# A change to a kernel

A Trainium2 kernel in Tile for eight cores. Each change is traced through the code before it is run; then its result is given, and at the end why.

## The inputs

From the reference program:

~~~python
kernel_name = 'mk_adj_resnorm_d1_adj_r2_1f7e69'
_drawn_inputs = setup_float32
def setup_float32(seed: int=0):
    np.random.seed(seed)
    _w = jnp.asarray
    def _rec_inputs():
        import jax
        import jax.numpy as jnp
        _gk = jax.random.key(0)
        x = -0.0001071 + 1.001 * jax.random.normal(jax.random.fold_in(_gk, 1), (8, 1500, 64), jnp.float32)
        _w = (1.0 + jnp.arange(1500, dtype=jnp.float32)) ** (-0.5)
        _w = _w / _w.mean()
        _pij = jnp.clip(0.0106667 * _w[:, None] * _w[None, :], 0.0, 1.0)
        _a = jax.random.uniform(jax.random.fold_in(_gk, 2), (8, 1500, 1500)) < _pij
        _af = _a.astype(jnp.float32)
        adj = _af
        return (x, adj)
    x, adj = _rec_inputs()
    def _L0_gnn_setup():
        import jax, jax.numpy as jnp
        import numpy as np
        B, N, F = (2, 1500, 64)
        H, OUT, ATT = (4, 16, 16)
        DENSITY = 0.01
        key = jax.random.key(0)
        ks = jax.random.split(key, 6)
        h = jax.random.normal(ks[0], (B, N, F), dtype=jnp.float32)
        a = (jax.random.uniform(ks[1], (B, N, N)) < DENSITY).astype(jnp.float32)
        glorot = lambda k, shape: jax.random.uniform(k, shape, jnp.float32, -1.0, 1.0) * jnp.sqrt(6.0 / (shape[-2] + shape[-1]))
        kernel = glorot(ks[2], (H, F, OUT))
        attention_kernel = glorot(ks[3], (H, F, ATT))
        attention_kernel_2 = glorot(ks[4], (H, F, ATT))
        bias = jax.random.normal(ks[5], (1, 1, H, OUT), dtype=jnp.float32) * 0.01
        return {'h': h, 'a': a, 'kernel': kernel, 'attention_kernel': attention_kernel, 'attention_kernel_2': attention_kernel_2, 'bias': bias}
    _L0_gnn_all = _L0_gnn_setup()
    _L0_gnn_in = {k: v for k, v in _L0_gnn_all.items() if k in ('kernel', 'attention_kernel', 'attention_kernel_2', 'bias')}
    del _L0_gnn_all
    return {'x': x, 'adj': adj, 'L0_gnn_kernel': _L0_gnn_in['kernel'], 'L0_gnn_attention_kernel': _L0_gnn_in['attention_kernel'], 'L0_gnn_attention_kernel_2': _L0_gnn_in['attention_kernel_2'], 'L0_gnn_bias': _L0_gnn_in['bias']}
def setup_float32(seed=0):
    import zlib
    import numpy as np
    out = dict(_drawn_inputs(seed))
    spreads = {}
    factors = {'L0_gnn_bias': 7.56}
    for name, (base, spread) in spreads.items():
        noise = np.random.default_rng([zlib.crc32(name.encode()), seed]).standard_normal(out[name].shape)
        drawn = base * np.exp(spread * noise) if base else spread * noise
        out[name] = jnp.asarray(drawn.astype(out[name].dtype))
    for name, factor in factors.items():
        out[name] = (out[name] * factor).astype(out[name].dtype)
    return out
def setup_inputs():
    return {k: jnp.asarray(v).astype(jnp.bfloat16) for k, v in setup_float32(0).items()}
~~~

## The kernel

This version passes the check below.

~~~python
import concourse.bass as bass
import concourse.tile as tile
from concourse import mybir
F32 = mybir.dt.float32
BF16 = mybir.dt.bfloat16
ACTF = mybir.ActivationFunctionType
OP = mybir.AluOpType
AX = mybir.AxisListType
ET = mybir.EngineType
N = 1500
NT = 12
CH = [(0, 464, 4), (464, 464, 4), (928, 444, 4), (1372, 128, 1)]
NC_ = len(CH)
MCH = [(0, 512), (512, 512), (1024, 476)]
MS = [min(128 * t, N - 128) for t in range(NT)]
PSC = 2.0 ** -11
ESC = 0.2 / PSC
def input_shard_spec():
    b = ("core_a", "core_b", "hbm")
    return {"x": (b, None, None), "adj": (b, None, None)}
def _units():
    return [(c, t, h) for c in range(NC_) for t in range(NT if c < 3 else NT // 4) for h in (0, 2, 1, 3)]
def kernel(tc, ins, outs):
    nc = tc.nc
    x, adj = ins["x"], ins["adj"]
    kern, k1, k2, bias = (ins["L0_gnn_kernel"], ins["L0_gnn_attention_kernel"],
                          ins["L0_gnn_attention_kernel_2"], ins["L0_gnn_bias"])
    out = outs[0]
    with (
        tc.sbuf_pool(name="const", bufs=1) as cp,
        tc.sbuf_pool(name="work", bufs=3) as wp,
        tc.sbuf_pool(name="fin", bufs=2) as fp,
        tc.psum_pool(name="zp", bufs=7) as zp,
        tc.psum_pool(name="ap", bufs=1) as ap_,
        tc.manual_schedule(engines={ET.PE, ET.Activation, ET.DVE}),
    ):
        xa = cp.tile([128, 3, 4, 64], BF16, name="xa")
        x3 = cp.tile([128, 1, 64], BF16, name="x3")
        xn = [xa[:, 0], xa[:, 1], xa[:, 2], x3[:]]
        ws = cp.tile([65, 4, 32], BF16, name="ws")
        wo = cp.tile([65, 4, 32], BF16, name="wo")
        wf = cp.tile([65, 4, 32], BF16, name="wf")
        nc.vector.memset(ws[:], 0.0)
        nc.vector.memset(wo[:], 0.0)
        nc.vector.memset(wf[:], 0.0)
        nc.sync.dma_start(out=xa[0:116, 0:2].rearrange("p c j f -> p c (j f)"),
                          in_=x[0, 0:928, :].rearrange("(c p j) f -> p c (j f)", c=2, j=4))
        nc.sync.dma_start(out=wo[0:64, :, 0:16], in_=k2[:, :, :].rearrange("h f d -> f h d"))
        nc.sync.dma_start(out=ws[0:64, :, 0:16], in_=k1[:, :, :].rearrange("h f d -> f h d"))
        nc.sync.dma_start(out=xa[0:111, 2], in_=x[0, 928:1372, :].rearrange("(p j) f -> p j f", j=4))
        nc.gpsimd.dma_start(out=x3[:, 0], in_=x[0, 1372:1500, :])
        nc.gpsimd.dma_start(out=wf[0:64, :, 0:16], in_=kern[:, :, :].rearrange("h f d -> f h d"))
        nc.gpsimd.dma_start(out=wf[64:65, :, 0:16], in_=bias[0, :, :, :])
        at = cp.tile([128, NT, 1376], BF16, name="at")
        at3 = cp.tile([128, NT, 128], BF16, name="at3")
        for n0, n1, cuts in ((0, 464, (0, 1, 4, 11)), (464, 928, (0, 11)), (928, 1376, (0, 11)), (1372, 1500, (0, 11))):
            dst = at3[:] if n0 == 1372 else at[:, :, n0:n1]
            for b0, b1 in zip(cuts[:-1], cuts[1:]):
                nc.sync.dma_start_transpose(out=dst[:, b0:b1], in_=adj[0, n0:n1, 128 * b0:128 * b1])
            nc.sync.dma_start_transpose(out=dst[:, 11:12], in_=adj[0, n0:n1, N - 128:N])
        warm = cp.tile([128, 512], BF16, name="warm")
        nc.vector.memset(warm[:], 0.0)
        idb = cp.tile([128, 128], BF16, name="idb")
        nc.gpsimd.memset(idb[:], 0.0)
        nc.gpsimd.affine_select(out=idb[:], in_=idb[:], compare_op=OP.not_equal, fill=1.0, base=0,
                                pattern=[[-1, 128]], channel_multiplier=1)
        cc4 = cp.tile([128, 4], F32, name="cc4")
        nc.gpsimd.memset(cc4[:], 0.0)
        nc.gpsimd.affine_select(out=cc4[:], in_=cc4[:], compare_op=OP.not_equal, fill=-1.0625, base=-16,
                                pattern=[[-32, 4]], channel_multiplier=1)
        ccol = cp.tile([128, 1], F32, name="ccol")
        nc.vector.reduce_sum(ccol[:], cc4[:], axis=AX.X)
        mask = [cp.tile([128, 1], F32, name=f"mask{i}") for i in range(2)]
        for i in range(2):
            for q in range(4):
                nc.vector.memset(mask[i][32 * q:32 * q + 32], 1.0 if q % 2 == i else 0.0)
        eshift = cp.tile([128, 1], F32, name="eshift")
        nc.vector.memset(eshift[:], ESC)
        epsc = cp.tile([128, 1], F32, name="epsc")
        nc.vector.memset(epsc[:], 1e-5)
        mhalf = cp.tile([128, 4], F32, name="mhalf")
        nc.vector.memset(mhalf[:], -0.5)
        nc.vector.memset(wo[64:65, :, 16:17], 1.0)
        nc.vector.memset(wf[64:65, :, 16:17], 1.0)
        xT = cp.tile([65, N], BF16, name="xT")
        for n0, w in ((0, 464), (464, 560), (1024, 476)):
            nc.vector.memset(xT[64:65, n0:n0 + w], 1.0)
        tb = cp.tile([65, 128], BF16, name="tb")
        fs1 = [cp.tile([128, 512], BF16, name=f"fs1{c}") for c in range(NC_)]
        fs2 = [cp.tile([128, 512], BF16, name=f"fs2{c}") for c in range(NC_)]
        fo = [[cp.tile([128, 512], BF16, name=f"fo{i}{c}") for c in range(3)] for i in range(2)]
        ft = [cp.tile([128, 4, 4, 32], BF16, name=f"ft{c}") for c in range(3)]
        res = [cp.tile([128, CH[c][2], 64], BF16, name=f"res{c}") for c in range(NC_)]
        for c in range(3):
            nc.gpsimd.memset(res[c][96:128], 0.0)
        fox = [cp.tile([128, 512], BF16, name=f"fox{c}") for c in range(3)]
        tl = cp.tile([128, 1], F32, name="tl")
        nc.scalar.activation(tl[:], epsc[:], ACTF.Exp, scale=-1.0)
        def flat(wt_):
            return wt_[:].rearrange("f h d -> f (h d)")
        def bank(shape, dtype, name):
            return zp.tile(shape, dtype, name=name, tag="z")
        wz = bank([128, 512], F32, "wz")
        def fill(n):
            for i in range(n):
                nc.tensor.matmul(wz[:], lhsT=warm[:, 0:128], rhs=warm[:], start=True, stop=True)
        fill(6)
        pta = bank([64, 2, 128], BF16, "pta")
        ptb = bank([64, 2, 128], BF16, "ptb")
        pt12 = ap_.tile([64, 2, 4, 128], BF16, name="pt12", tag="agg")
        def trx(c, pt, js):
            P = CH[c][1] // CH[c][2]
            for i, j in enumerate(js):
                nc.tensor.transpose(pt[:, i, 0:P], xn[c][0:P, j, :], idb[0:P, 0:P])
        def evx(eng, c, pt, js):
            n0, w, J = CH[c]
            o = xT[0:64, n0:n0 + w].rearrange("f (p j) -> f j p", j=J)[:, js[0]:js[-1] + 1]
            eng(o, pt[:, 0:len(js), 0:w // J])
        def proj(dst, w_, n0, w):
            nc.tensor.matmul(dst[:, 0:w], lhsT=flat(w_), rhs=xT[:, n0:n0 + w], start=True, stop=True)
        def mkfs2(c):
            w = CH[c][1]
            nc.gpsimd.tensor_scalar(fs2[c][:, 0:w], fs1[c][:, 0:w], 0.25, ccol[:], OP.mult, OP.add)
        trx(0, pta, (0, 1))
        trx(0, ptb, (2, 3))
        trx(1, pt12[:, 0], range(4))
        evx(nc.vector.tensor_copy, 0, pta, (0, 1))
        evx(nc.scalar.copy, 0, ptb, (2, 3))
        pp0 = bank([128, 512], F32, "pp0")
        pp1 = bank([128, 512], F32, "pp1")
        proj(pp0, ws, 0, 464)
        proj(pp1, wo, 0, 384)
        trx(2, pt12[:, 1], range(4))
        nc.scalar.mul(fs1[0][:, 0:464], pp0[:, 0:464], PSC)
        nc.vector.tensor_scalar_mul(fo[0][0][:, 0:128], pp1[:, 0:128], mask[0][:])
        nc.vector.tensor_scalar_mul(fo[1][0][:, 0:128], pp1[:, 0:128], mask[1][:])
        mkfs2(0)
        def late0():
            evx(nc.scalar.copy, 1, pt12[:, 0], range(4))
            proj(pp1[:, 384:512], wo, 384, 128)
            nc.scalar.activation(fo[0][0][:, 128:512], pp1[:, 128:512], ACTF.Copy, scale=mask[0][:])
            nc.scalar.activation(fo[1][0][:, 128:512], pp1[:, 128:512], ACTF.Copy, scale=mask[1][:])
            nc.vector.tensor_scalar_mul(tb[64:65, :], wf[64:65].rearrange("f h d -> f (h d)"), 1e-30)
        units = _units()
        U = len(units)
        S = U // 2
        first = {c: min(k for k, u in enumerate(units) if u[0] == c) // 2 for c in range(NC_)}
        last = {c: max(k for k, u in enumerate(units) if u[0] == c) // 2 for c in range(NC_)}
        onact = {k for k in range(U) if k % 9 == 4 and 18 < k and units[k][0] < 3
                 and k // 2 < last[units[k][0]] - 2}
        wd = [CH[0][1], CH[1][1], CH[2][1], 512]
        zt, wts = {}, {}
        agg = [None] * NC_
        asb = [None] * NC_
        pending = []
        def mslice(t):
            if t < 11:
                return t // 4, 128 * (t % 4)
            return 2, MS[11] - 1024
        def pieces(k):
            c, t, h = units[k]
            return [(0, t)] if c < 3 else [(128 * q, 4 * t + q) for q in range(4)]
        def ndup(k):
            return 1 if k < 4 or k >= 40 else 3 if k < 10 else 2
        def score(k, rhs, first_):
            c, t, h = units[k]
            w = CH[c][1]
            r = 64 * (h // 2)
            z = zt[k]
            return [dict(out=z[:, o:o + w], lhsT=fo[h % 2][mslice(q)[0]][r:r + 64, mslice(q)[1]:mslice(q)[1] + 128],
                         rhs=rhs[c][r:r + 64, 0:w], start=first_ and o == 0, stop=not first_ or c < 3,
                         skip_group_check=True) for o, q in pieces(k)]
        def issue(lists):
            for group in zip(*lists):
                for kw in group:
                    o = kw.pop("out")
                    nc.tensor.matmul(o, **kw)
        def emit_S(ks):
            for k in ks:
                zt[k] = bank([128, 512], F32, "z")
            for i in range(ndup(ks[0])):
                issue([score(k, fs1, True) for k in ks])
        def emit_S2(ks):
            issue([score(k, fs2, False) for k in ks])
        def amask(k):
            c, t, h = units[k]
            n0, w = CH[c][:2]
            if c < 3:
                return at[:, t, n0:n0 + w]
            return at3[:, 4 * t:4 * t + 4].rearrange("p q n -> p (q n)")
        def emit_relu(k):
            z = zt[k][:, 0:wd[units[k][0]]]
            if k in onact:
                nc.scalar.activation(z, z, ACTF.Relu)
            else:
                nc.vector.scalar_tensor_tensor(z, z, 0.0, amask(k), OP.max, OP.add)
        def emit_exp(k):
            c, t, h = units[k]
            w, W = CH[c][1], wd[c]
            z = zt[k]
            wt = wp.tile([128, 512], BF16, name="wt", tag="wt", bufs=24)
            if k in onact:
                w0 = wp.tile([128, 512], BF16, name="w0", tag="w0", bufs=3)
                nc.scalar.activation(w0[:, 0:W], z[:, 0:W], ACTF.Exp, scale=ESC, bias=eshift[:])
                nc.gpsimd.tensor_tensor(wt[:, 0:W], w0[:, 0:W], amask(k), OP.mult)
            else:
                nc.scalar.activation(wt[:, 0:W], z[:, 0:W], ACTF.Exp, scale=ESC)
            for o, q in pieces(k):
                pending.append((k, c, q, h, wt[:, o:o + w]))
        def special(what, c):
            if what == "T":
                z = bank([128, CH[c][2], 4, 32], BF16, "T")
                transT(c, z)
            elif what == "ft":
                z = bank([128, 512], F32, "pz")
                for q in range(4):
                    m0 = MS[4 * c + q]
                    nc.tensor.matmul(z[:, 128 * q:128 * q + 128], lhsT=xT[:, m0:m0 + 128], rhs=flat(wf),
                                     start=True, stop=True)
            elif what == "x":
                z = bank([64, 1, 128], BF16, "pt3")
                trx(3, z, (0,))
            elif what == "fo":
                z = bank([128, 512], F32, "pz")
                proj(z, wo, *MCH[c])
            else:
                z = bank([128, 512], F32, "pz")
                proj(z, ws, *CH[c][:2])
            return z
        def consume(what, c, z, p):
            if what == "T":
                fin_start(c, z)
                fin_rc(c)
                at_step(p + 1, lambda: fin_y(c, nc.gpsimd))
                at_step(p + 3, lambda: fin_stats(c))
                at_step(p + 4, lambda: (fin_out(c, nc.gpsimd), exchange(c)))
            elif what == "ft":
                nc.scalar.copy(ft[c][:].rearrange("p t h d -> p (t h d)"), z[:])
                if c == 2:
                    at_step(p + 1, lambda: nc.vector.memset(ft[2][0:36, 3], 0.0))
            elif what == "x":
                evx(nc.scalar.copy, 3, z, (0,))
            elif what == "fo":
                w = MCH[c][1]
                nc.scalar.copy(fox[c][:, 0:w], z[:, 0:w])
                for i in range(2):
                    at_step(p + 1 + i, lambda i=i: nc.vector.tensor_scalar_mul(fo[i][c][:, 0:w], fox[c][:, 0:w],
                                                                               mask[i][:]))
            else:
                w = CH[c][1]
                nc.scalar.mul(fs1[c][:, 0:w], z[:, 0:w], PSC)
                mkfs2(c)
        stage = {}
        def at_step(p, fn):
            stage.setdefault(p, []).append(fn)
        def emit_G(item):
            _, c, t, h, wv = item
            w = CH[c][1]
            if agg[c] is None:
                agg[c] = ap_.tile([128, 512], F32, name="agg", tag="agg")
                nc.tensor.matmul(agg[c][:, 0:w], lhsT=tb[64:65, :], rhs=xT[64:65, CH[c][0]:CH[c][0] + w], start=True, stop=False,
                                 skip_group_check=True)
            if t == 11:
                lhsT = ft[2][:, 3, h, :]
            else:
                lhsT = ft[t // 4][:, t % 4, h, :]
            nc.tensor.matmul(agg[c][32 * h:32 * h + 32, 0:w], lhsT=lhsT, rhs=wv, start=False,
                             stop=(t == NT - 1), skip_group_check=True)
        def emit_asb(c):
            w = CH[c][1]
            asb[c] = fp.tile([128, 512], BF16, name="asb")
            (nc.vector.tensor_copy if c == 3 else nc.scalar.copy)(asb[c][:, 0:w], agg[c][:, 0:w])
        def transT(c, T):
            n0, w, J = CH[c]
            for j in range(J):
                nc.tensor.transpose(T[0:w // J, j].rearrange("p h d -> p (h d)"),
                                    asb[c][:, 0:w].rearrange("q (p j) -> q j p", j=J)[:, j, :], idb[:])
        fin = {}
        def fin_start(c, T):
            P, J = CH[c][1] // CH[c][2], CH[c][2]
            f = fin[c] = dict(T=T, P=P, J=J)
            f["rc"] = fp.tile([128, 4 * J, 1], F32, name="rc")
            f["y"] = fp.tile([128, J, 64], F32, name="y")
            f["bs"] = fp.tile([128, J, 6], F32, name="bs")
            f["mv"] = fp.tile([128, J, 2], F32, name="mv")
            f["rs"] = fp.tile([128, J], F32, name="rs")
        def fin_rc(c):
            f = fin[c]
            P = f["P"]
            f["Tm"] = f["T"][0:P].rearrange("p j h d -> p (j h) d")
            nc.vector.reciprocal(f["rc"][0:P], f["Tm"][:, :, 16:17])
        def fin_y(c, eng):
            f = fin[c]
            P, y, J = f["P"], f["y"], f["J"]
            yv = y[0:P].rearrange("p j (h d) -> p (j h) d", h=4)
            nc.vector.scalar_tensor_tensor(yv, f["Tm"][:, :, 0:16], 0.0, f["rc"][0:P].broadcast_to((P, 4 * J, 16)),
                                           OP.max, OP.mult)
            eng.tensor_tensor(y[0:P], y[0:P], xn[c][0:P], OP.add)
        def fin_stats(c):
            f = fin[c]
            P = f["P"]
            for j in range(f["J"]):
                nc.vector.bn_stats(f["bs"][0:P, j], f["y"][0:P, j])
            for j in range(f["J"]):
                nc.vector.bn_aggr(f["mv"][0:P, j], f["bs"][0:P, j])
        def fin_out(c, eng):
            f = fin[c]
            P, y, mv, rs, J = f["P"], f["y"], f["mv"], f["rs"], f["J"]
            if c < 3:
                nc.gpsimd.tensor_tensor(rs[0:P], mv[0:P, :, 1], epsc[0:P].broadcast_to((P, J)), OP.add)
                nc.gpsimd.tensor_tensor(rs[0:P], rs[0:P], mhalf[0:P], OP.pow)
                eng.tensor_tensor(y[0:P], y[0:P], mv[0:P, :, 0:1].broadcast_to((P, J, 64)), OP.subtract)
                eng.tensor_tensor(res[c][0:P], y[0:P],
                                  rs[0:P].rearrange("p (j o) -> p j o", o=1).broadcast_to((P, J, 64)), OP.mult)
            else:
                nc.scalar.activation(rs[0:P], mv[0:P, :, 1], ACTF.Sqrt, bias=epsc[0:P])
                nc.vector.reciprocal(rs[0:P], rs[0:P])
                nc.vector.tensor_scalar(res[c][0:P, 0], y[0:P, 0], mv[0:P, 0, 0:1], rs[0:P], OP.subtract, OP.mult)
        every = [cp.tile([128, 8, 64 * CH[c][2]], BF16, name=f"every{c}") for c in range(NC_)]
        def exchange(c):
            n0, w, J = CH[c]
            with tc.collective(replica_groups=[list(range(8))], shared_outs=[every[c][:]], sems=1) as cc:
                (recv,) = cc.sems
                inc = cc.remote_dma_broadcast_einops(every[c][:], res[c][:].rearrange("p j d -> p (j d)"),
                                                     remote_sem=recv, repeat="R p f -> S p R f")
                cc.wait_inc(recv, inc, acquire=[every[c][:]])
            nc.sync.dma_start(out=out[:, n0:n0 + w, :].rearrange("b (p j) d -> p b (j d)", j=J),
                              in_=every[c][0:w // J])
        specials = {-1: ("ft", 0), 2: ("fo", 1), 4: ("ft", 1), 6: ("x", 3), 8: ("fo", 2), 11: ("ft", 2), 14: ("fs", 1),
                    17: ("fs", 2), 20: ("fs", 3)}
        specials.update({last[c] + 2: ("T", c) for c in range(3)})
        flushed = -1
        for p in range(3):
            emit_S([2 * p, 2 * p + 1])
            if p == 0:
                late0()
        at_step(1, lambda: evx(nc.vector.tensor_copy, 2, pt12[:, 1], range(4)))
        taken = {}
        def take(p):
            if p in specials:
                taken[p] = special(*specials[p])
        take(-1)
        for p in range(S + 3):
            ks = [2 * p, 2 * p + 1] if p < S else []
            for k in ks:
                if k not in onact:
                    emit_relu(k)
            for fn in stage.pop(p, []):
                fn()
            if ks:
                emit_S2(ks)
            for c in range(NC_):
                if flushed >= c and asb[c] is None and p >= last[c] + 2:
                    emit_asb(c)
            for k in (2 * p + 4, 2 * p + 5):
                if k in onact:
                    emit_relu(k)
            for k in ks:
                emit_exp(k)
            if p - 1 in taken:
                consume(*specials[p - 1], taken[p - 1], p)
            if p == S - 1:
                nc.scalar.activation(tl[:], eshift[:], ACTF.Sqrt)
            if p + 3 < S:
                emit_S([2 * p + 6, 2 * p + 7])
            take(p)
            def ready(it):
                return it[0] // 2 + (3 if it[0] in onact else 1) <= p and (it[1] == 0 or asb[it[1] - 1] is not None)
            if p > 0 and (p % 2 or any(last[c] < p <= last[c] + 3 for c in range(NC_))):
                n = 0
                while n < len(pending) and ready(pending[n]):
                    n += 1
                go = sorted(pending[:n], key=lambda it: (it[1], it[2], it[3]))
                del pending[:n]
                for it in go:
                    emit_G(it)
                    c = it[1]
                    if p > last[c] and it is [g for g in go if g[1] == c][-1] and not any(q[1] == c for q in pending):
                        flushed = c
        if asb[3] is None:
            emit_asb(3)
        T = bank([128, 1, 4, 32], BF16, "T")
        transT(3, T)
        fin_start(3, T)
        fin_rc(3)
        fin_y(3, nc.vector)
        fin_stats(3)
        fin_out(3, nc.vector)
        exchange(3)
~~~

## The check

Each version is built for the chip and then run in the instruction-level simulator with its race detector on. The run must end, and the outputs must be finite and agree with the reference within bounds. A version can fail by a data race, a semaphore race, a deadlock, NaN or inf, wrong values, a read of memory that it has not written, or a refusal by the build. The simulator fills memory that was never written with NaN and refuses most reads of bytes that still belong to an earlier tile. Tile gives a tile its slot at its first write; tiles of one tag take their slots in the order in which the code first writes them, while other ready work may be reordered; a deadlock over slots is found when the kernel is built.

## Change 1, to the kernel above

~~~diff
--- before.py
+++ after.py
@@ -98,7 +98,9 @@
         nc.scalar.activation(tl[:], epsc[:], ACTF.Exp, scale=-1.0)
         def flat(wt_):
             return wt_[:].rearrange("f h d -> f (h d)")
-        def bank(shape, dtype, name):
+        freed = []
+        def bank(shape, dtype, name, step=-1):
+            freed.append(step)
             return zp.tile(shape, dtype, name=name, tag="z")
         wz = bank([128, 512], F32, "wz")
         def fill(n):
@@ -171,13 +173,13 @@
                          rhs=rhs[c][r:r + 64, 0:w], start=first_ and o == 0, stop=not first_ or c < 3,
                          skip_group_check=True) for o, q in pieces(k)]
         def issue(lists):
-            for group in zip(*lists):
-                for kw in group:
+            for i in range(max(len(l) for l in lists)):
+                for kw in [l[i] for l in lists if i < len(l)]:
                     o = kw.pop("out")
                     nc.tensor.matmul(o, **kw)
         def emit_S(ks):
             for k in ks:
-                zt[k] = bank([128, 512], F32, "z")
+                zt[k] = bank([128, 512], F32, "z", k // 2)
             for i in range(ndup(ks[0])):
                 issue([score(k, fs1, True) for k in ks])
         def emit_S2(ks):
@@ -207,24 +209,24 @@
                 nc.scalar.activation(wt[:, 0:W], z[:, 0:W], ACTF.Exp, scale=ESC)
             for o, q in pieces(k):
                 pending.append((k, c, q, h, wt[:, o:o + w]))
-        def special(what, c):
+        def special(what, c, p):
             if what == "T":
-                z = bank([128, CH[c][2], 4, 32], BF16, "T")
+                z = bank([128, CH[c][2], 4, 32], BF16, "T", p + 1)
                 transT(c, z)
             elif what == "ft":
-                z = bank([128, 512], F32, "pz")
+                z = bank([128, 512], F32, "pz", p + 1)
                 for q in range(4):
                     m0 = MS[4 * c + q]
                     nc.tensor.matmul(z[:, 128 * q:128 * q + 128], lhsT=xT[:, m0:m0 + 128], rhs=flat(wf),
                                      start=True, stop=True)
             elif what == "x":
-                z = bank([64, 1, 128], BF16, "pt3")
+                z = bank([64, 1, 128], BF16, "pt3", p + 1)
                 trx(3, z, (0,))
             elif what == "fo":
-                z = bank([128, 512], F32, "pz")
+                z = bank([128, 512], F32, "pz", p + 1)
                 proj(z, wo, *MCH[c])
             else:
-                z = bank([128, 512], F32, "pz")
+                z = bank([128, 512], F32, "pz", p + 1)
                 proj(z, ws, *CH[c][:2])
             return z
         def consume(what, c, z, p):
@@ -330,15 +332,15 @@
                     17: ("fs", 2), 20: ("fs", 3)}
         specials.update({last[c] + 2: ("T", c) for c in range(3)})
         flushed = -1
-        for p in range(3):
-            emit_S([2 * p, 2 * p + 1])
-            if p == 0:
-                late0()
+        emit_S([0, 1])
+        late0()
+        emit_S([2, 3])
+        nxt = 4
         at_step(1, lambda: evx(nc.vector.tensor_copy, 2, pt12[:, 1], range(4)))
         taken = {}
         def take(p):
             if p in specials:
-                taken[p] = special(*specials[p])
+                taken[p] = special(*specials[p], p)
         take(-1)
         for p in range(S + 3):
             ks = [2 * p, 2 * p + 1] if p < S else []
@@ -352,7 +354,7 @@
             for c in range(NC_):
                 if flushed >= c and asb[c] is None and p >= last[c] + 2:
                     emit_asb(c)
-            for k in (2 * p + 4, 2 * p + 5):
+            for k in (2 * p + 2, 2 * p + 3):
                 if k in onact:
                     emit_relu(k)
             for k in ks:
@@ -361,8 +363,15 @@
                 consume(*specials[p - 1], taken[p - 1], p)
             if p == S - 1:
                 nc.scalar.activation(tl[:], eshift[:], ACTF.Sqrt)
-            if p + 3 < S:
-                emit_S([2 * p + 6, 2 * p + 7])
+            new = []
+            while nxt < U and nxt <= 2 * p + 7 and (freed[len(freed) + len(new) - 7] < p if len(new) < 7 else False):
+                new.append(nxt)
+                nxt += 1
+            while nxt < min(U, 2 * p + 4):
+                new.append(nxt)
+                nxt += 1
+            for i in range(0, len(new), 2):
+                emit_S(new[i:i + 2])
             take(p)
             def ready(it):
                 return it[0] // 2 + (3 if it[0] in onact else 1) <= p and (it[1] == 0 or asb[it[1] - 1] is not None)
~~~

### Trace

1. Hunks in order.
 a. `bank` takes `step` and appends it to `freed`; tag "z", 7 banks.
 b. `issue` walks lists of unequal length instead of `zip`.
 c. `emit_S` tags each score bank with `k // 2`.
 d. `special` takes `p` and tags its bank `p + 1`.
 e. The prologue emits units 0-3 instead of 0-5; `nxt = 4`; `take` passes `p`.
 f. The early relu of `onact` units moves from k = 2p+4, 2p+5 to 2p+2, 2p+3.
 g. The fixed `emit_S([2p+6, 2p+7])` becomes a loop driven by `freed`, a forced loop to 2p+4, and pairs cut from `new`.

2. Python names. `freed` is only appended inside `bank`; `nxt` changes in the kernel's own body. `take(-1)` passes -1, giving the ft bank tag 0, and `if p - 1 in taken` consumes it at step 0. The index `len(freed)+len(new)-7` starts at 3 and stays below `len(freed)` because `len(new) < 7` is tested. No bad index.

3. Start. Banks by index: wz, pta, ptb, pp0, pp1 (0-4, tag -1), z0, z1 (0), z2, z3 (1), ft (0): ten. Index 7 (z2) follows wz, 8 follows pta, and 9 (ft) follows ptb, whose reader `evx(nc.scalar.copy, 0, ptb, (2, 3))` is already queued. Step 0: freed[3], freed[4] are -1, freed[5]=0 is not below 0, so z4, z5 come out. They reuse pp0 and pp1, whose readers sit in `fs1[0]`'s mul, the fo multiplies and `late0`, all earlier. No cycle.

4. First trips.
 - Step 1: freed[5], freed[6]=0, giving z6, z7.
 - Step 2: freed[7], [8]=1, [9]=0, giving z8, z9, z10; then fo1 at index 17.
 - Step 3: freed[11]=2, giving z11.
 - Step 4: z12, z13, then ft1 at index 21.
 - Step 5: z14. Step 6: z15-z17, then x at 26. Step 7: z18, z19. Step 8: z20, z21, then fo2 at 31. Step 9: z22, z23.
 
 `nxt` after steps 0-9 is 6, 8, 11, 12, 14, 15, 18, 20, 22, 24. The forced bound 2p+4 is 4, 6, 8, 10, 12, 14, 16, 18, 20, 22, so that loop never runs here.

5. Could the moved relu meet a missing `zt[k]`? The loop only guarantees units through 2p+1 before step p, yet the relu reads up to 2p+3. The `onact` units are among those with k%9 == 4 above 18: 22, 31, 40, 49, 58, 67 and on. Unit 22 is read at step 10 and was emitted at step 9. Continuing: `nxt` after steps 10-23 is 26, 29, 30, 32, 34, 36, 38, 41, 42, 44, 46, 48, 50, 53. Unit 31 is read at step 14, `nxt` before it 32. Unit 40 at step 19, `nxt` 42. Unit 49 at step 23, `nxt` 50. All exist, some by a narrow margin.

6. Middle and the T banks. `nxt` after steps 24-32 is 55, 57, 58, 60, 62, 65, 67, 69, 71. Unit 58 is read at step 28 and was written at step 27; 67 is read at 32 and was written at 31. Without specials the bank seven back is z(k-7), so the condition gives k ≤ 2p+6 and `nxt` = 2p+7, beyond what the next relu needs. T1 at step 49 drops step 50 to `nxt` 106, steps 51 and 52 to 108 and 110, and step 53 recovers 113. The relu at step 51 needs at most 105, at 52 at most 107, at 53 at most 109. T2 at step 73 behaves the same, by when units reach 152; the rest arrive at 74 and 75. The suspicion closes on these counts.

7. Can a special's bank wait for a reader queued after it? Each needs at most that the banks up to the one seven back have been read: index 17 → z4 (exp step 2), 21 → z8 (4), 26 → z12 (6), 31 → z16 (8), 39 → z22 (11), 45 → z28 (14), 53 → z34 (17), 59 → z40 (20), T0 at 71 → z50 (25), T1 → z98 (49), T2 → z146 (73). Every one is the current step's exp, and `emit_exp` precedes `take(p)`. PE waits for ACT work whose own PE input, `emit_S2`, was issued earlier. No deadlock.

8. T's tag is optimistic. It says P+1, but `at_step(p + 1, lambda: fin_y(...))` reads T at P+2. T0 (index 71, taken at 25) is read at 27, while the bank seven on, index 78, comes at step 29. For T1 the bank seven on is z111, at step 53, against a read at 51. Each wait is satisfied by work already queued, and Tile orders the reuse anyway.

9. Relu timing. For unit k it now lies in step k//2 - 1, and `emit_S2` for it in step k//2. The order S, relu, S2, exp is kept. The relu waits on an S emitted one step earlier, whose bank waited only on still older readers. The Trainium skill's PSUM page says a ScalarE write leaves `has_written` alone, so S2 adds to the rectified score; same meaning as before.

10. Unequal lists and odd groupings. Pairs such as [15, 16] and [95, 96] mix t or chunk, but each `score` takes its own w, fs and row half. Units 15 (h=3) and 16 (h=0) use rows 64 and 0 in different banks; adjacent units always alternate row halves, and no bank is written from two row tiles within a score. [143, 144] has lists of 1 and 4: `zip` would have dropped three pieces of unit 144, but the new index loop issues all four. Unit 144's piece at o=0 carries `start` and clears its bank; the others overwrite cleared bits. Its q=0 piece still comes first.

11. Duplicates. `ndup(ks[0])` for a mixed group only changes how often a started score repeats. Each repeat restarts at o=0 and rewrites the same values before any relu. Result unchanged.

12. Are inputs ready? `nxt <= 2 * p + 7` means no unit is emitted earlier than before. z16 comes at step 6, after the fo[0][1] write at step 4 and fo[1][1] at 5; z32 at 14, after fo[.][2] at 10 and 11; z48 at 22, after fs1[1] at 15. Chunk 3 comes long after fs3.

13. Tail and the rest. At S = 78 all 156 units are out, `ks` is empty after that, and the final T finds released banks. `pending`, `wt` with 24 buffers, agg, asb and the exchange are untouched; exp and G positions in the step order do not move. SBUF and PSUM sizes are equal.

14. Weighing. The riskiest access is the early relu's `zt[k]`, guaranteed by no bound in the loop, only by the counts; those show each `onact` unit emitted by `emit_S(new[i:i + 2])` in an earlier step. Slot order and the unequal issue also close. The forecast is a pass, with remaining doubt in slot behaviour under the longer irregular sequence.

Verdict before the run: it passes the check (chance of passing: 90 in 100).

### Result

The version passed the check.

## Why change 1 passed

A near version read memory that it had not written, or went out of bounds:

~~~text
concourse.bass_interp.WorkerFailure: Worker process crashed during simulation: 1 (exit code 1), 3 (exit code 1), 5 (exit code 1), 6 (exit code 1), 7 (exit code 1), 8 (exit code 1)
Worker 1 raised RuntimeError: Attempt to read data for psum tensor z_1404 (id: 165) accessed memory that's potentially conflicting with
- pz_478 (line 104, id: 42)
- z_1028 (line 104, id: 114)
- z_1367 (line 104, 
~~~

From that version to this one:

~~~diff
--- before.py
+++ after.py
@@ -174,6 +174,6 @@
                          skip_group_check=True) for o, q in pieces(k)]
         def issue(lists):
-            for group in zip(*lists):
-                for kw in group:
+            for i in range(max(len(l) for l in lists)):
+                for kw in [l[i] for l in lists if i < len(l)]:
                     o = kw.pop("out")
                     nc.tensor.matmul(o, **kw)
~~~

The riskiest place is the uneven issue of score matmuls. The new loop leaves `nxt` at 2p+7 in the steady state, so `new` starts on an odd unit, and `emit_S(new[i:i + 2])` at step 69 forms the group [143, 144]. Unit 143 (chunk 2) has one entry in its `score` list; unit 144 (chunk 3) has four, one for each 128 columns. `for kw in [l[i] for l in lists if i < len(l)]` still issues all four.

The near version differs only there. Its `zip(*lists)` stops after one entry, so columns 128:512 of unit 144's bank get no score. At step 72 `emit_relu` reads all of `wd[3]` = 512 columns. Three quarters of them still hold older tiles of tag "z", which fits the message: psum tensor `z_1404` "potentially conflicting with" `pz_478`, `z_1028` and others. The message does not name the unit, but [143, 144] is the only group whose lists differ in length, so the lines that differ can leave only unit 144's bank short of scores.

The deciding rule, that most reads of bytes belonging to an earlier tile are refused, comes from the check and its message. In the kernel before the change every group was (2p, 2p+1), and chunk 3 starts at the even unit 144, so both lists were always equally long and `zip` lost nothing.

On a chip. No chip run of this version is shown, and a pass in the simulator leaves that open.

The trace in hindsight. The forecast was right, and step 10 decided it: it found [143, 144], the lists of 1 and 4, and the three pieces `zip` would drop. The near run confirms that such a loss is fatal.

Step 9 is false where it says the relu "waits on an S emitted one step earlier". That holds for units 22, 31, 58 and 67, but unit 40 is emitted at step 17 and its relu sits in step 19, two steps later. The order is unharmed.

The `nxt` values of steps 4 to 6, the seven-back pairs of step 7 and the T1 counts 106, 108, 110, 113 recount the same. The pass settles the doubt about slot behaviour under the irregular sequence in the simulator, and step 5's doubt about a missing `zt[k]`.

To carry over. When a change regroups work that was issued in fixed pairs, find the groups that straddle a boundary where the item lists differ in length, and check that the interleaving loop still issues every entry before a full-width read.
